# A change to a kernel

A Trainium2 kernel in Tile for eight cores. Each change is traced through the code before it is run; then its result is given, and at the end why.

## The inputs

From the reference program:

~~~python
kernel_name = 'mk_adj_preln_d2_adj_r2_cf1ab8'
~~~

The reference program's inputs, by name, type and shape, before any split over the cores:

~~~text
x: bfloat16 [4096, 128]
adj: bfloat16 [4096, 4096]
L0_gnn_W: bfloat16 [128, 128]
L0_gnn_a: bfloat16 [256, 1]
L1_gnn_v_node_feats: bfloat16 [4096, 128]
L1_gnn_uv_W1: bfloat16 [128, 128]
L1_gnn_uv_b1: bfloat16 [128]
L1_gnn_uv_W2: bfloat16 [128, 128]
L1_gnn_uv_b2: bfloat16 [128]
L1_gnn_uv_W3: bfloat16 [128, 128]
L1_gnn_uv_b3: bfloat16 [128]
L1_gnn_vu_W1: bfloat16 [128, 128]
L1_gnn_vu_b1: bfloat16 [128]
L1_gnn_vu_W2: bfloat16 [128, 128]
L1_gnn_vu_b2: bfloat16 [128]
L1_gnn_vu_W3: bfloat16 [128, 128]
L1_gnn_vu_b3: bfloat16 [128]
~~~

## The kernel

This version passes the check below.

~~~python
from concourse import mybir
from concourse.masks import make_identity
BF = mybir.dt.bfloat16
F32 = mybir.dt.float32
I32 = mybir.dt.int32
ALU = mybir.AluOpType
ACT = mybir.ActivationFunctionType
AX = mybir.AxisListType
ET = mybir.EngineType
C8 = ("core_a", "core_b", "hbm")
G8 = [list(range(8))]
NEG = -9.0e15
TOP = 30.0
HIGH = 68.0
LOW = -76.0
def input_shard_spec():
    return {"adj": (C8, None), "x": (C8, None)}
def kernel(tc, ins, outs):
    nc = tc.nc
    adj, x, out = ins["adj"], ins["x"], outs[0]
    PE, DVE, SC, PL, SP = nc.tensor, nc.vector, nc.scalar, nc.gpsimd, nc.sync
    with tc.sbuf_pool(name="cst", bufs=1) as cst, tc.sbuf_pool(name="l0", bufs=1) as l0, \
            tc.sbuf_pool(name="rot", bufs=2) as rot:
        ms = tc.manual_schedule()
        ms.__enter__()
        xs = cst.tile([128, 4, 128], BF, name="xs")
        SP.dma_start(out=xs[:], in_=x[:, :].rearrange("(p b) f -> p b f", p=128))
        W = cst.tile([128, 128], BF, name="W")
        SC.dma_start(out=W[:], in_=ins["L0_gnn_W"][:, :])
        a2 = cst.tile([128, 2], BF, name="a2")
        PL.dma_start(out=a2[:], in_=ins["L0_gnn_a"][:, :].rearrange("(c p) o -> p (c o)", p=128))
        av = adj[:, :].rearrange("(p b) j -> p b j", p=128)
        chunks = [rot.tile([128, 4, 512], BF, name=f"ch{R}", tag="ch", bufs=4) for R in range(4)]
        def load_chunk(R):
            SP.dma_start(out=chunks[R][:], in_=av[:, :, R * 512:(R + 1) * 512])
        for R in range(4):
            load_chunk(R)
        wt = {}
        for pre in ("uv", "vu"):
            for i in (1, 2, 3):
                wt[pre, i] = (cst.tile([128, 128], BF, name=f"{pre}W{i}"),
                              cst.tile([128, 1] if i < 3 else [128, 128], BF, name=f"{pre}b{i}"))
        def load_weights():
            for pre in ("uv", "vu"):
                for i in (1, 2, 3):
                    t, tb = wt[pre, i]
                    if (pre, i) == ("uv", 1):
                        PL.memset(t[0:1, 0:1], 0.0)
                    SP.dma_start(out=t[:], in_=ins[f"L1_gnn_{pre}_W{i}"][:, :])
                    bsrc = ins[f"L1_gnn_{pre}_b{i}"]
                    SP.dma_start(out=tb[:], in_=bsrc[:].rearrange("(p o) -> p o", o=1) if i < 3 else bsrc[:].rearrange("(o f) -> o f", o=1).to_broadcast([128, 128]))
        zeros = cst.tile([128, 512], BF, name="zeros")
        DVE.memset(zeros[:], 0.0)
        ones = cst.tile([1, 128], BF, name="ones")
        DVE.memset(ones[:], 1.0)
        tiny = cst.tile([1, 132], BF, name="tiny")
        DVE.memset(tiny[:], 0.0)
        DVE.memset(tiny[:, 128:129], 1e-37)
        onesc = cst.tile([128, 1], F32, name="onesc")
        DVE.memset(onesc[:], 1.0)
        warm = cst.tile([1, 128], BF, name="warm")
        SC.activation(warm[:], ones[:], ACT.Exp)
        mhalf = cst.tile([128, 4], F32, name="mhalf")
        DVE.memset(mhalf[:], -0.5)
        ident = cst.tile([128, 128], BF, name="ident")
        make_identity(nc, ident[:])
        ident32 = cst.tile([128, 128], F32, name="ident32")
        PL.tensor_copy(ident32[:], ident[:])
        nident = cst.tile([128, 128], BF, name="nident")
        PL.tensor_scalar(nident[:], ident[:], -1.0, None, op0=ALU.mult)
        onesr = cst.tile([1, 128], F32, name="onesr")
        PL.memset(onesr[:], 1.0)
        topr = cst.tile([1, 128], F32, name="topr")
        PL.memset(topr[:], TOP)
        AT = [l0.tile([128, 4, 512], BF, name=f"AT{R}") for R in range(8)]
        Mp = [rot.tile([128, 8, 512], BF, name=f"M{R}", tag="M", bufs=4) for R in range(4)]
        M = [Mp[R // 2][:, (R % 2) * 4:(R % 2) * 4 + 4, :] for R in range(8)]
        x1 = [cst.tile([128, 128], F32, name=f"x1_{b}") for b in range(4)]
        hwA = l0.tile([128, 8, 4, 128], BF, name="hwA")
        hws = [l0.tile([128, 4, 128], BF, name=f"hws{R}") for R in range(8)]
        sA = l0.tile([128, 8, 4, 2], BF, name="sA")
        s2A = l0.tile([128, 8, 4, 2], BF, name="s2A")
        fA = l0.tile([128, 8, 3], F32, name="fA")
        onesb = cst.tile([128, 1], BF, name="onesb")
        DVE.memset(onesb[:], 1.0)
        eA = l0.tile([128, 8, 4], F32, name="eA")
        e2A = l0.tile([128, 8, 4, 2], F32, name="e2A")
        uA = [[l0.tile([128, 8, 128], BF, name=f"uA{r}_{t}") for t in range(4)] for r in range(5)]
        oA = [l0.tile([128, 8, 2, 128], BF, name=f"oA{t}") for t in range(2)]
        pA = l0.tile([128, 8, 2], F32, name="pA")
        bufs = [pA, sA, s2A, fA, hwA, eA, e2A] + [t for row in uA for t in row] + oA
        cm = tc.collective(replica_groups=G8, shared_outs=[t[:] for t in bufs], sems=30)
        cc = cm.__enter__()
        def ln_stats(src, n):
            st = rot.tile([128, n, 6], F32, name="st", tag="st")
            mv = rot.tile([128, n, 2], F32, name="mv", tag="mv")
            rs = rot.tile([128, n], F32, name="rs", tag="rs")
            for b in range(n):
                DVE.bn_stats(st[:, b, :], src[:, b, :])
                DVE.bn_aggr(mv[:, b, :], st[:, b, :])
            PL.tensor_scalar(rs[:], mv[:, :, 1], 1e-5, None, op0=ALU.add)
            PL.tensor_tensor(out=rs[:], in0=rs[:], in1=mhalf[:, 0:n], op=ALU.pow)
            return mv, rs
        with tc.psum_pool(name="pe", bufs=1) as pse, tc.psum_pool(name="pt", bufs=4) as pst, \
                tc.psum_pool(name="pm", bufs=2) as psm:
            epx = pse.tile([128, 160], F32, name="epx")
            ep, mx = epx[:, 0:32].rearrange("p (b c) -> p b c", c=8), epx[:, 32:160]
            wu = psm.tile([128, 512], F32, name="wu", tag="wu", bufs=1)
            def warmup(n):
                for i in range(n):
                    PE.matmul(wu[:], zeros[:, 0:128], zeros[:], start=True, stop=True)
            warmup(5)
            PE.matmul(epx[:], zeros[:, 0:128], zeros[:, 0:160], start=True, stop=False, skip_group_check=True)
            mv, rs = ln_stats(xs, 4)
            wT_ps = psm.tile([128, 128], BF, name="wTps", tag="m")
            PE.transpose(wT_ps[:], W[:], ident[:])
            wT = l0.tile([128, 128], BF, name="wT")
            SC.copy(wT[:], wT_ps[:])
            w12_ps = psm.tile([128, 2, 128], F32, name="w12ps", tag="m")
            warmup(1)
            for c in range(2):
                PE.matmul(w12_ps[:, c, :], a2[:, c:c + 1].to_broadcast([128, 128]), wT[:], start=True, stop=True)
            warmup(3)
            w12 = l0.tile([128, 2, 128], F32, name="w12")
            SC.copy(w12[:], w12_ps[:])
            r32 = l0.tile([128, 4, 128], F32, name="r32")
            for b in range(4):
                DVE.tensor_scalar(r32[:, b, :], xs[:, b, :], mv[:, b, 0:1], 0.0, op0=ALU.subtract, op1=ALU.max)
            def scores(c, name):
                s_r = l0.tile([128, 4], F32, name="sr" + name)
                for b in range(4):
                    jk = rot.tile([128, 128], F32, name="jk", tag="jk")
                    DVE.tensor_tensor_reduce(out=jk[:], in0=r32[:, b, :], in1=w12[:, c, :], scale=1.0, scalar=0.0,
                                             op0=ALU.mult, op1=ALU.add, accum_out=s_r[:, b:b + 1])
                sx = l0.tile([128, 4, 2], BF, name="sx" + name)
                s32 = l0.tile([128, 4], F32, name="s32" + name)
                DVE.tensor_tensor(out=s32[:], in0=s_r[:], in1=rs[:], op=ALU.mult)
                DVE.tensor_tensor(out=sx[:, :, 0], in0=s_r[:], in1=rs[:], op=ALU.mult)
                DVE.tensor_tensor(out=sx[:, :, 1], in0=s32[:], in1=sx[:, :, 0], op=ALU.subtract)
                return sx
            sx = scores(0, "1")
            h = l0.tile([128, 4, 128], BF, name="h")
            def make_h(b):
                PL.tensor_scalar(h[:, b, :], r32[:, b, :], rs[:, b:b + 1], None, op0=ALU.mult)
            make_h(0)
            make_h(1)
            inc = cc.remote_dma_broadcast_einops(sA[:], sx[:], remote_sem=cc.sems[0], repeat="R p b f -> S p R b f")
            cc.wait_inc(cc.sems[0], inc, acquire=[sA[:]])
            make_h(2)
            make_h(3)
            ng = l0.tile([128, 8], F32, name="ng")
            def neg_act(R):
                jn = rot.tile([128, 4, 512], BF, name="jn", tag="jn2", bufs=2)
                SC.activation(jn[:], AT[R][:], ACT.Relu, scale=-1e30, accum_out=ng[:, R:R + 1])
            tpd = {}
            def trans_pe(R):
                tps = tpd[R] = []
                for t2 in range(4 if R == 7 else 2):
                    tp = pst.tile([128, 2, 512], BF, name="tp", tag="tp")
                    for tt in range(1 if R == 7 else 2):
                        t = t2 if R == 7 else t2 * 2 + tt
                        for b in range(4):
                            PE.transpose(tp[:, tt, b * 128:(b + 1) * 128], chunks[R][:, b, t:t + 509:4], ident[:])
                    tps.append(tp)
                if R < 4:
                    chunks.append(rot.tile([128, 4, 512], BF, name=f"ch{R + 4}", tag="ch", bufs=4))
                    if R == 0:
                        DVE.memset(chunks[4][0:1, 0, 0:2], 0.0)
                    load_chunk(R + 4)
            def trans_post(R):
                tps = tpd[R]
                lo, hi = slice(0, 2), slice(2, 4)
                if R == 7:
                    SC.activation(M[R][:, 2, :], tps[2][:, 0, :], ACT.Sign)
                    for t in (0, 1, 3):
                        DVE.tensor_scalar(M[R][:, t, :], tps[t][:, 0, :], 0.0, None, op0=ALU.is_gt)
                    return
                SC.copy(AT[R][:, lo, :], tps[0][:])
                if R == 6:
                    DVE.tensor_copy(AT[R][:, hi, :], tps[1][:])
                    SC.activation(M[R][:, 2, :], AT[R][:, 2, :], ACT.Sign)
                    DVE.tensor_scalar(M[R][:, lo, :], AT[R][:, lo, :], 0.0, None, op0=ALU.is_gt)
                    DVE.tensor_scalar(M[R][:, 3, :], AT[R][:, 3, :], 0.0, None, op0=ALU.is_gt)
                    return
                if R > 0:
                    DVE.tensor_copy(AT[R][:, hi, :], tps[1][:])
                else:
                    SC.copy(AT[R][:, hi, :], tps[1][:])
                for sl in (lo, hi):
                    DVE.tensor_scalar(M[R][:, sl, :], AT[R][:, sl, :], 0.0, None, op0=ALU.is_gt)
            def trans(R):
                trans_pe(R)
                trans_post(R)
            def epass(R):
                ts = (0, 1, 2, 3) if R < 6 else (0, 1, 3, 2) if R == 6 else (0, 1, 2, 3)
                for t in ts:
                    for b in range(4):
                        last = R == 7 and t == 3 and b == 3
                        PE.matmul(ep[:, b, 0:2], M[R][:, t, b * 128:(b + 1) * 128], sA[:, R, t, :], start=False, stop=last, skip_group_check=True)
            trans(0)
            PE.matmul(mx, onesr[:], topr[:], start=False, stop=False, skip_group_check=True)
            trans(1)
            trans(2)
            hT_ps = psm.tile([128, 4, 128], BF, name="hTps", tag="m")
            for b in range(4):
                PE.transpose(hT_ps[:, b, :], h[:, b, :], ident[:])
            hT = l0.tile([128, 4, 128], BF, name="hT")
            SC.copy(hT[:], hT_ps[:])
            epass(0)
            trans(3)
            epass(1)
            trans(4)
            hw_ps = psm.tile([128, 4, 128], F32, name="hwps", tag="m")
            for b in range(4):
                PE.matmul(hw_ps[:, b, :], hT[:, b, :], W[:], start=True, stop=True)
            hw = l0.tile([128, 4, 128], BF, name="hw")
            SC.copy(hw[:], hw_ps[:])
            inc = cc.remote_dma_broadcast_einops(hwA[:], hw[:], remote_sem=cc.sems[1], repeat="R p b f -> S p R b f")
            cc.wait_inc(cc.sems[1], inc, acquire=[hwA[:]])
            load_weights()
            epass(2)
            trans(5)
            epass(3)
            trans(6)
            epass(4)
            trans(7)
            epass(5)
            epass(6)
            epass(7)
            for t in (0, 1):
                DVE.tensor_copy(AT[7][:, t, :], tpd[7][t][:, 0, :])
            e0 = l0.tile([128, 4], F32, name="e0")
            DVE.tensor_reduce(out=e0[:], in_=ep[:, :, 0:2], axis=AX.X, op=ALU.add)
            e1 = l0.tile([128, 4], F32, name="e1")
            DVE.scalar_tensor_tensor(e1[:], e0[:], 0.2, e0[:], op0=ALU.mult, op1=ALU.max)
            inc = cc.remote_dma_broadcast_einops(eA[:], e1[:], remote_sem=cc.sems[2], repeat="R p b -> S p R b")
            cc.wait_inc(cc.sems[2], inc, acquire=[eA[:]])
            for t in (2, 3):
                SC.copy(AT[7][:, t, :], tpd[7][t][:, 0, :])
            warmup(3)
            pmax = l0.tile([128, 1], BF, name="pmax")
            DVE.tensor_reduce(out=pmax[:], in_=e1[:], axis=AX.X, op=ALU.max)
            PE.matmul(mx, pmax[:].to_broadcast([128, 128]), nident[:], start=False, stop=True, skip_group_check=True)
            nsh = l0.tile([128, 1], F32, name="nsh")
            DVE.tensor_reduce(out=nsh[:], in_=mx, axis=AX.X, op=ALU.min)
        with tc.psum_pool(name="px", bufs=1) as psx, tc.psum_pool(name="pq", bufs=3) as psq:
            fw = {p: {} for p in ("uv", "vu")}
            early = True
            def ev(name, shape, dt, ps, scale=None):
                t = cst.tile(shape, dt, name=name)
                if early:
                    SC.activation(t[:], ps[:], ACT.Copy, scale=1.0 if scale is None else scale)
                elif scale is None:
                    DVE.tensor_copy(t[:], ps[:])
                else:
                    DVE.tensor_scalar(t[:], ps[:], scale, None, op0=ALU.mult)
                return t
            def p_tr(p, i):
                ps = psq.tile([128, 128], BF, name="trps", tag="q")
                PE.transpose(ps[:], wt[p, i][0][:], ident[:])
                fw[p][f"W{i}T"] = ev(f"{p}W{i}T", [128, 128], BF, ps)
            def p_mm(p, key, lhsT, rhs, shape, dt=BF):
                ps = psq.tile(shape, F32, name="mmps", tag="q")
                PE.matmul(ps[:], lhsT, rhs, start=True, stop=True)
                fw[p][key] = ev(p + key, shape, dt, ps, 0.01)
            def p_c2(p):
                f = fw[p]
                p_mm(p, "c2a", wt[p, 2][0][:], wt[p, 1][1][:], [128, 1], F32)
                c2 = f["c2"] = cst.tile([128, 1], F32, name=p + "c2")
                DVE.tensor_tensor(out=c2[:], in0=f["c2a"][:], in1=wt[p, 2][1][:], op=ALU.add)
                f["b1s"] = cst.tile([128, 1], F32, name=p + "b1s")
                DVE.tensor_scalar(f["b1s"][:], wt[p, 1][1][:], 0.99, None, op0=ALU.mult)
            wu2 = psq.tile([128, 512], F32, name="wu2", tag="s", bufs=1)
            def warmup2(n):
                for i in range(n):
                    PE.matmul(wu2[:], zeros[:, 0:128], zeros[:], start=True, stop=True)
            def p_w12(p):
                p_mm(p, "W12", fw[p]["W1T"][:], wt[p, 2][0][:], [128, 128])
            prep = [(p_tr, "uv", 1), (p_tr, "vu", 1), (p_w12, "uv"), (p_c2, "uv"), (p_w12, "vu"), (p_c2, "vu")]
            def prep_step():
                if prep:
                    f, *a = prep.pop(0)
                    f(*a)
            w32 = l0.tile([128, 8, 4], F32, name="w32")
            SC.activation(w32[:], eA[:], ACT.Exp, bias=nsh[:])
            G = [psx.tile([128, 132], F32, name=f"G{b}", tag=f"X{b}") for b in range(4)]
            for b in range(4):
                PE.matmul(G[b][:], ones[:], tiny[:], start=True, stop=False, skip_group_check=True)
            prep_step()
            prep_step()
            warmup2(1)
            early = False
            w = l0.tile([128, 8, 4], BF, name="w")
            def hw_scale(k):
                R, t = k // 4, k % 4
                (DVE if k < 20 else PL).tensor_scalar(hws[R][:, t, :], hwA[:, R, t, :], w32[:, R, t:t + 1], None, op0=ALU.mult)
            for k in list(range(8)) + list(range(20, 32)):
                hw_scale(k)
            DVE.tensor_copy(w[:], w32[:])
            zf = l0.tile([128, 3], F32, name="zf")
            pm = l0.tile([128, 2], F32, name="pm")
            incs = {}
            def send(r, b, src):
                incs[r, b] = cc.remote_dma_broadcast_einops(uA[r][b][:], src[:], remote_sem=cc.sems[4 + 4 * r + b], repeat="R p f -> S p R f")
            def arrive(r, b):
                cc.wait_inc(cc.sems[4 + 4 * r + b], incs[r, b], acquire=[uA[r][b][:]])
            tl = {}
            def tail(b, between=()):
                rz = rot.tile([128, 1], F32, name="rz", tag="rz")
                mv = rot.tile([128, 2], F32, name="mvt", tag="mvt")
                st = rot.tile([128, 6], F32, name="stt", tag="stt")
                rst = rot.tile([128, 1], F32, name="rst", tag="rst")
                rl = rot.tile([128, 128], F32, name="rl", tag="rl")
                DVE.reciprocal(rz[:], G[b][:, 128:129])
                DVE.scalar_tensor_tensor(x1[b][:], G[b][:, 0:128], rz[:], xs[:, b, :], op0=ALU.mult, op1=ALU.add)
                for f in between:
                    f()
                DVE.bn_stats(st[:], x1[b][:])
                DVE.bn_aggr(mv[:], st[:])
                DVE.tensor_scalar(rst[:], mv[:, 1:2], 1e-5, None, op0=ALU.add)
                PL.tensor_tensor(out=rst[:], in0=rst[:], in1=mhalf[:, 0:1], op=ALU.pow)
                DVE.tensor_scalar(rl[:], x1[b][:], mv[:, 0:1], 0.0, op0=ALU.subtract, op1=ALU.max)
                tl[b] = rl, rst
            def tail_s(b, tag):
                rl, rst = tl[b]
                u = rot.tile([128, 128], BF, name="u0", tag=f"{tag}{b}")
                DVE.tensor_scalar(u[:], rl[:], rst[:], None, op0=ALU.mult)
                return u
            gi, zq, step = 0, [], 0
            def gmm(k, b):
                R, t = k // 4, k % 4
                bl = slice(b * 128, (b + 1) * 128)
                PE.matmul(G[b][:, 0:128], AT[R][:, t, bl], hws[R][:, t, :], start=False, stop=k == 31, skip_group_check=True)
                zq.append((k, b))
            def zmm(n):
                while zq and n > 0:
                    n -= 1
                    k, b = zq.pop(0)
                    R, t = k // 4, k % 4
                    PE.matmul(G[b][:, 128:129], M[R][:, t, b * 128:(b + 1) * 128], w[:, R, t:t + 1], start=False, stop=k == 31, skip_group_check=True)
            for R in range(8):
                neg_act(R)
            nk = 8
            for k in range(16):
                for b in range(4):
                    gmm(k, b)
                    if k >= 6:
                        zmm(1)
                while nk < min(20, 2 * k + 10):
                    hw_scale(nk)
                    nk += 1
                if k >= 5 and k % 2:
                    prep_step()
            DVE.tensor_reduce(out=pm[:, 0:1], in_=eA[:], axis=AX.XY, op=ALU.max)
            DVE.tensor_reduce(out=pm[:, 1:2], in_=eA[:], axis=AX.XY, op=ALU.min)
            DVE.tensor_scalar(zf[:, 0:1], pm[:, 0:1], nsh[:], HIGH, op0=ALU.add, op1=ALU.is_gt)
            DVE.tensor_scalar(zf[:, 1:2], pm[:, 1:2], nsh[:], LOW, op0=ALU.add, op1=ALU.is_lt)
            zold, zq = zq, []
            for b in range(4):
                zq += [v for v in zold if v[1] == b]
                for k in range(16, 32):
                    gmm(k, b)
                    zmm(2)
                    if k in (20, 26) and b < 3:
                        prep_step()
                zmm(99)
                tail(b, [lambda: send(0, b - 1, tail_s(b - 1, "un"))] if b else [])
            send(0, 3, tail_s(3, "un"))
            DVE.tensor_reduce(out=zf[:, 2:3], in_=ng[:], axis=AX.X, op=ALU.max)
            inc = cc.remote_dma_broadcast_einops(fA[:], zf[:], remote_sem=cc.sems[3], repeat="R p c -> S p R c")
            cc.wait_inc(cc.sems[3], inc, acquire=[fA[:]])
            fm = l0.tile([128, 1], F32, name="fm")
            DVE.tensor_reduce(out=fm[:], in_=fA[:], axis=AX.XY, op=ALU.max)
            flag = l0.tile([1, 1], I32, name="flag")
            def set_flag():
                fl_ps = psq.tile([1, 1], F32, name="flps", tag="s", bufs=1)
                PE.matmul(fl_ps[:], onesc[:], fm[:], start=True, stop=True)
                DVE.tensor_scalar(flag[:], fl_ps[:], 0.0, None, op0=ALU.is_gt)
            def send_slow(r, b, src):
                incs["slow", r, b] = cc.remote_dma_broadcast_einops(uA[r][b][:], src[:], remote_sem=cc.sems[14 + r], repeat="R p f -> S p R f")
            def arrive_slow(r):
                cc.wait_inc(cc.sems[14 + r], sum(incs["slow", r, b] for b in range(4)), acquire=[uA[r][b][:] for b in range(4)])
            X = [g[:, 0:128] for g in G]
            st = {}
            def unit(r, t, b, slow):
                S = st.setdefault((r, slow), dict(seen=[0] * 4, xb={}, p1={}, p2={}, arrived=set()))
                if t not in S["arrived"]:
                    S["arrived"].add(t)
                    if not slow:
                        arrive(r, t)
                if r == 4 and b == 3 and not slow:
                    last_unit(t, S["seen"][b])
                    S["seen"][b] += 8
                    return
                for R in range(8):
                    k = S["seen"][b]
                    PE.matmul(X[b], uA[r][t][:, R, :], AT[R][:, t, b * 128:(b + 1) * 128], start=k == 0, stop=k == 31)
                    S["seen"][b] += 1
                if k == 31:
                    S["xb"][b] = rot.tile([128, 128], BF, name="xb", tag=f"xb{b}")
                    DVE.tensor_copy(S["xb"][b][:], X[b])
            x3b = cst.tile([128, 128], F32, name="x3b")
            x3c = cst.tile([128, 128], F32, name="x3c")
            Xh = []
            def last_unit(t, k):
                if not Xh:
                    Xh.append(psq.tile([128, 64], F32, name="Xh", tag="s", bufs=1))
                    st[4, False]["xb"][3] = rot.tile([128, 128], BF, name="xb", tag="xb3")
                for hf in range(2):
                    dst = X[3][:, 0:64] if hf == 0 else Xh[0][:]
                    for R in range(8):
                        PE.matmul(dst, uA[4][t][:, R, :], AT[R][:, t, 384 + hf * 64:448 + hf * 64], start=k + R == 0, stop=k + R == 31)
                    if k == 24:
                        DVE.tensor_copy(st[4, False]["xb"][3][:, hf * 64:hf * 64 + 64], dst)
            def last_mlp(g):
                S = st[4, False]
                W1, W2, W3 = (wt["uv", i][0] for i in (1, 2, 3))
                f = fw["uv"]
                if g == 1:
                    S["p1"][3] = rot.tile([128, 128], BF, name="p1", tag="p13")
                elif g == 2:
                    S["p2"][3] = rot.tile([128, 128], BF, name="p2", tag="p23")
                    S["z2"] = rot.tile([128, 128], BF, name="z2", tag="z23")
                else:
                    S["un"] = rot.tile([128, 128], BF, name="un", tag="un3")
                for hf in range(2):
                    hs = slice(hf * 64, hf * 64 + 64)
                    xb, p1, p2 = S["xb"][3][:, hs], S["p1"][3][:, hs], S["p2"][3] if g > 1 else None
                    q = psq.tile([128, 128], F32, name=f"q{g}", tag="q")
                    if g == 1:
                        PE.matmul(q[:, 0:64], W1[:], xb, start=True, stop=True)
                        SC.activation(p1, q[:, 0:64], ACT.Relu, bias=f["b1s"][:], scale=0.99)
                    elif g == 2:
                        PE.matmul(q[:, 0:64], f["W12"][:], xb, start=True, stop=False)
                        PE.matmul(q[:, 0:64], W2[:], p1, start=False, stop=True)
                        z2 = S["z2"][:, hs]
                        SC.activation(z2, q[:, 0:64], ACT.Identity, bias=f["c2"][:])
                        DVE.scalar_tensor_tensor(p2[:, hs], z2, 0.01, z2, op0=ALU.mult, op1=ALU.max)
                    else:
                        PE.matmul(q[0:64 + hf * 64, :], p2[:, 0:64 + hf * 64], W3[:], start=True, stop=True)
                        za = rot.tile([128, 128], F32, name="za", tag="z33")
                        zb = rot.tile([128, 128], F32, name="zb", tag="z32")
                        DVE.tensor_tensor(out=za[hs, :], in0=q[hs, :], in1=x3b[hs, :], op=ALU.add)
                        DVE.scalar_tensor_tensor(zb[hs, :], q[hs, :], 0.01, x3c[hs, :], op0=ALU.mult, op1=ALU.add)
                        DVE.tensor_tensor(out=S["un"][hs, :], in0=za[hs, :], in1=zb[hs, :], op=ALU.max)
                        incs[5, 3, hf] = cc.remote_dma_broadcast_einops(oA[1][hs, :, 1, :], S["un"][hs, :], remote_sem=cc.sems[27 + 2 * hf],
                                                                        repeat="R p f -> S p R f")
            def mlp(r, g, b, slow):
                S = st[r, slow]
                if r == 4 and b == 3 and not slow:
                    return last_mlp(g)
                p = "uv" if r % 2 == 0 else "vu"
                W1, W2, W3 = (wt[p, i][0] for i in (1, 2, 3))
                f = fw[p]
                xb, p1, p2 = S["xb"], S["p1"], S["p2"]
                q = psq.tile([128, 128], F32, name=f"q{g}", tag="q")
                if g == 1:
                    PE.matmul(q[:], W1[:], xb[b][:], start=True, stop=True)
                    p1[b] = rot.tile([128, 128], BF, name="p1", tag=f"p1{b}")
                    SC.activation(p1[b][:], q[:], ACT.Relu, bias=f["b1s"][:], scale=0.99)
                elif g == 2:
                    PE.matmul(q[:], f["W12"][:], xb[b][:], start=True, stop=False)
                    PE.matmul(q[:], W2[:], p1[b][:], start=False, stop=True)
                    z2 = rot.tile([128, 128], BF, name="z2", tag=f"z2{b}")
                    SC.activation(z2[:], q[:], ACT.Identity, bias=f["c2"][:])
                    p2[b] = rot.tile([128, 128], BF, name="p2", tag=f"p2{b}")
                    DVE.scalar_tensor_tensor(p2[b][:], z2[:], 0.01, z2[:], op0=ALU.mult, op1=ALU.max)
                else:
                    PE.matmul(q[:], p2[b][:], W3[:], start=True, stop=True)
                    z3 = rot.tile([128, 128], F32, name="z3", tag=f"z3{b}")
                    un = rot.tile([128, 128], BF, name="un", tag=f"un{b}")
                    DVE.tensor_tensor(out=z3[:], in0=q[:], in1=wt[p, 3][1][:], op=ALU.add)
                    if r < 4:
                        DVE.scalar_tensor_tensor(un[:], z3[:], 0.01, z3[:], op0=ALU.mult, op1=ALU.max)
                        (send_slow if slow else send)(r + 1, b, un)
                    else:
                        DVE.scalar_tensor_tensor(z3[:], z3[:], 0.01, z3[:], op0=ALU.mult, op1=ALU.max)
                        DVE.tensor_tensor(out=un[:], in0=z3[:], in1=x1[b][:], op=ALU.add)
                        incs[5, b] = cc.remote_dma_broadcast_einops(oA[b // 2][:, :, b % 2, :], un[:], remote_sem=cc.sems[24] if slow else cc.sems[24 + b],
                                                                    repeat="R p f -> S p R f")
            SEQ = (
                "001 002 003 010 013 023 021 011 031 012 0m11 033 0m21 032 0m13 0m31 022 0m23 000 020 0m12 030 0m33 0m22 112 0m10 110 0m32 0m20 111 "
                "113 0m30 133 132 130 120 122 100 123 1m10 102 1m20 103 1m12 121 1m30 1m13 101 131 1m22 1m23 1m11 1m32 1m21 202 1m33 200 1m31 203 "
                "201 221 222 231 211 232 2m11 212 2m21 210 2m12 230 2m31 220 213 2m22 2m10 223 233 2m32 2m20 311 2m13 310 2m30 2m23 313 312 2m33 "
                "322 321 323 301 303 333 330 3m13 331 3m23 320 3m11 300 3m33 3m21 332 3m10 302 3m31 3m20 3m12 3m30 3m22 431 432 3m32 430 412 411 "
                "401 402 421 422 4m11 410 4m12 4m21 400 4m22 420 4m31 413 4m32 4m10 423 4m20 403 433 4m30 4m13 4m23 4m33 ").split()
            CUT = 24
            def play(a, b):
                for i in range(a, b):
                    v = SEQ[i]
                    if i == 9:
                        set_flag()
                    if i == 12:
                        cond.append(nc.values_load(flag[:], engines=(ET.PE, ET.DVE, ET.Activation, ET.Pool, ET.SP), min_val=0, max_val=1))
                    if v[1] == "m":
                        mlp(int(v[0]), int(v[2]), int(v[3]), False)
                    else:
                        unit(int(v[0]), int(v[1]), int(v[2]), False)
            def slow_round(r):
                arrive_slow(r)
                for b in range(4):
                    for t in range(4):
                        unit(r, t, b, True)
                for g in (1, 2, 3):
                    for b in range(4):
                        mlp(r, g, b, True)
            cond = []
            play(0, CUT)
            ov = out[:, :].rearrange("(r p b) f -> p r b f", r=8, p=128)
            def store(b0, b1):
                SP.dma_start(out=ov[:, :, b0:b1, :], in_=oA[b0 // 2][:, :, b0 % 2:b0 % 2 + b1 - b0, :])
            with tc.If(cond[0] > 0, preferred_fallthrough_block=False) as cmp:
                sx2 = scores(1, "2")
                inc = cc.remote_dma_broadcast_einops(s2A[:], sx2[:], remote_sem=cc.sems[12], repeat="R p b f -> S p R b f")
                cc.wait_inc(cc.sems[12], inc, acquire=[s2A[:]])
                en = psq.tile([128, 4, 8], F32, name="en", tag="q")
                PE.matmul(en[:].rearrange("p b c -> p (b c)"), zeros[:, 0:128], zeros[:, 0:32], start=True, stop=False, skip_group_check=True)
                for R in range(8):
                    N = rot.tile([128, 4, 512], BF, name="N", tag="N", bufs=2)
                    Mr = rot.tile([128, 4, 512], BF, name="Mr", tag="jn2", bufs=2)
                    DVE.tensor_scalar(N[:], AT[R][:], 0.0, None, op0=ALU.is_lt)
                    DVE.tensor_scalar(Mr[:], AT[R][:], 0.0, None, op0=ALU.is_gt)
                    for t in range(4):
                        for b in range(4):
                            bl = slice(b * 128, (b + 1) * 128)
                            for o, m, sv in ((0, N, sA), (2, N, s2A), (4, Mr, s2A), (6, Mr, sA)):
                                PE.matmul(en[:, b, o:o + 2], m[:, t, bl], sv[:, R, t, :], start=False,
                                          stop=(R == 7 and t == 3 and b == 3 and o == 6), skip_group_check=True)
                en0 = rot.tile([128, 4, 4], F32, name="en0", tag="en0", bufs=1)
                DVE.tensor_reduce(out=en0[:], in_=en[:].rearrange("p b (c h) -> p b c h", h=2), axis=AX.X, op=ALU.add)
                en1 = rot.tile([128, 4, 2], F32, name="en1", tag="en1", bufs=1)
                DVE.tensor_tensor(out=en1[:, :, 0], in0=en0[:, :, 3], in1=en0[:, :, 1], op=ALU.add)
                DVE.tensor_tensor(out=en1[:, :, 1], in0=en0[:, :, 0], in1=en0[:, :, 2], op=ALU.add)
                e2 = rot.tile([128, 4, 2], F32, name="e2", tag="e2", bufs=1)
                DVE.scalar_tensor_tensor(e2[:], en1[:], 0.2, en1[:], op0=ALU.mult, op1=ALU.max)
                inc = cc.remote_dma_broadcast_einops(e2A[:], e2[:], remote_sem=cc.sems[13], repeat="R p b c -> S p R b c")
                cc.wait_inc(cc.sems[13], inc, acquire=[e2A[:]])
                def score(R):
                    c = rot.tile([128, 4, 512], F32, name="c", tag="M", bufs=4)
                    q = rot.tile([128, 4, 512], F32, name="q", tag="M", bufs=4)
                    DVE.tensor_scalar(c[:], AT[R][:], 0.0, NEG, op0=ALU.is_equal, op1=ALU.mult)
                    for i, op in ((0, ALU.is_gt), (1, ALU.is_lt)):
                        DVE.scalar_tensor_tensor(q[:], AT[R][:], 0.0, e2A[:, R, :, i:i + 1].to_broadcast([128, 4, 512]), op0=op, op1=ALU.mult)
                        DVE.tensor_tensor(out=c[:], in0=c[:], in1=q[:], op=ALU.add)
                    return c, q
                mm = rot.tile([128, 2, 512], F32, name="mm", tag="mm", bufs=1)
                for R in range(8):
                    c, q = score(R)
                    DVE.tensor_reduce(out=q[:, 0, :], in_=c[:].rearrange("p t i -> p i t"), axis=AX.X, op=ALU.max)
                    if R == 0:
                        DVE.tensor_copy(mm[:, 0, :], q[:, 0, :])
                    else:
                        DVE.tensor_tensor(out=mm[:, 0, :], in0=mm[:, 0, :], in1=q[:, 0, :], op=ALU.max)
                mc = rot.tile([128, 4], F32, name="mc", tag="mc", bufs=1)
                ones32 = rot.tile([128, 128], F32, name="ones32", tag="ones32", bufs=1)
                DVE.memset(ones32[:], 1.0)
                for b in range(4):
                    bl = slice(b * 128, (b + 1) * 128)
                    mt = psq.tile([128, 128], F32, name="mt", tag="q")
                    PE.transpose(mt[:], mm[:, 0, bl], ident32[:])
                    DVE.tensor_reduce(out=mc[:, b:b + 1], in_=mt[:], axis=AX.X, op=ALU.max)
                    dg = rot.tile([128, 128], F32, name="dg", tag="dg", bufs=1)
                    DVE.tensor_scalar(dg[:], ident32[:], mc[:, b:b + 1], None, op0=ALU.mult)
                    mb_ps = psq.tile([128, 128], F32, name="mbps", tag="q")
                    PE.matmul(mb_ps[:], ones32[:], dg[:], start=True, stop=True)
                    DVE.tensor_copy(mm[:, 1, bl], mb_ps[:])
                for b in range(4):
                    PE.matmul(G[b][:], ones[:], tiny[:], start=True, stop=False, skip_group_check=True)
                for R in range(8):
                    c, q = score(R)
                    DVE.tensor_tensor(out=c[:], in0=c[:], in1=mm[:, 1:2, :].to_broadcast([128, 4, 512]), op=ALU.subtract)
                    E = rot.tile([128, 4, 512], BF, name="E", tag="N", bufs=2)
                    P = rot.tile([128, 4, 512], BF, name="P", tag="jn2", bufs=2)
                    SC.activation(E[:], c[:], ACT.Exp)
                    DVE.tensor_tensor(out=P[:], in0=E[:], in1=AT[R][:], op=ALU.mult)
                    for t in range(4):
                        for b in range(4):
                            bl = slice(b * 128, (b + 1) * 128)
                            k = R * 4 + t
                            PE.matmul(G[b][:, 0:128], P[:, t, bl], hwA[:, R, t, :], start=False, stop=k == 31, skip_group_check=True)
                            PE.matmul(G[b][:, 128:129], E[:, t, bl], onesb[:], start=False, stop=k == 31, skip_group_check=True)
                for b in range(4):
                    tail(b)
                    send_slow(0, b, tail_s(b, "us"))
                for r in range(5):
                    slow_round(r)
                cc.wait_inc(cc.sems[24], sum(incs[5, b] for b in range(4)), acquire=[o[:] for o in oA])
                store(0, 2)
                store(2, 4)
            with cmp.Else():
                inc = cc.remote_dma_broadcast_einops(pA[:], zf[:, 0:2], remote_sem=cc.sems[28], repeat="R p c -> S p R c")
                cc.wait_inc(cc.sems[28], inc, acquire=[pA[:]])
                mid = next(i for i, v in enumerate(SEQ) if v[0] == "2") + 14
                play(CUT, mid)
                PL.tensor_tensor(out=x3b[:], in0=x1[3][:], in1=wt["uv", 3][1][:], op=ALU.add)
                PL.tensor_scalar(x3c[:], wt["uv", 3][1][:], 0.01, None, op0=ALU.mult)
                PL.tensor_tensor(out=x3c[:], in0=x3c[:], in1=x1[3][:], op=ALU.add)
                play(mid, len(SEQ))
                for b in range(2):
                    cc.wait_inc(cc.sems[24 + b], incs[5, b], acquire=[oA[0][:, :, b, :]])
                for hf in range(2):
                    ps = slice(hf * 64, hf * 64 + 64)
                    SP.dma_start(out=ov[ps, :, 0:2, :], in_=oA[0][ps, :, :, :])
                cc.wait_inc(cc.sems[26], incs[5, 2], acquire=[oA[1][:, :, 0, :]])
                for hf in range(2):
                    ps = slice(hf * 64, hf * 64 + 64)
                    cc.wait_inc(cc.sems[27 + 2 * hf], incs[5, 3, hf], acquire=[oA[1][ps, :, 1, :]])
                    SP.dma_start(out=ov[ps, :, 2:4, :], in_=oA[1][ps, :, :, :])
            cm.__exit__(None, None, None)
            ms.__exit__(None, None, None)
~~~

## The check

Each version is built for the chip and then run in the instruction-level simulator with its race detector on. The run must end, and the outputs must be finite and agree with the reference within bounds. A version can fail by a data race, a semaphore race, a deadlock, NaN or inf, wrong values, a read of memory that it has not written, or a refusal by the build. The simulator fills memory that was never written with NaN and refuses most reads of bytes that still belong to an earlier tile. Tile gives a tile its slot at its first write; tiles of one tag take their slots in the order in which the code first writes them, while other ready work may be reordered; a deadlock over slots is found when the kernel is built.

## Change 1, to the kernel above

~~~diff
--- before.py
+++ after.py
@@ -484,7 +484,7 @@
                 "201 221 222 231 211 232 2m11 212 2m21 210 2m12 230 2m31 220 213 2m22 2m10 223 233 2m32 2m20 311 2m13 310 2m30 2m23 313 312 2m33 "
                 "322 321 323 301 303 333 330 3m13 331 3m23 320 3m11 300 3m33 3m21 332 3m10 302 3m31 3m20 3m12 3m30 3m22 431 432 3m32 430 412 411 "
                 "401 402 421 422 4m11 410 4m12 4m21 400 4m22 420 4m31 413 4m32 4m10 423 4m20 403 433 4m30 4m13 4m23 4m33 ").split()
-            CUT = 24
+            CUT = 14
             def play(a, b):
                 for i in range(a, b):
                     v = SEQ[i]
~~~

### Trace

1. Single hunk: `CUT = 24` becomes `CUT = 14`. `play(0, CUT)` runs before `tc.If`, and `play(CUT, mid)` runs in the Else. Ten SEQ entries, indices 14 to 23, move into the Else: 0m13, 0m31, 022, 0m23, 000, 020, 0m12, 030, 0m33, 0m22. Touched: PSUM X[0] and X[2], tag `q`, rot tags xb/p1/z2/p2/z3/un, and the sends on sems 9 and 11. No shape changes.

2. Indices: 0:001, 1:002, 2:003, 3:010, 4:013, 5:023, 6:021, 7:011, 8:031, 9:012, 10:0m11, 11:033, 12:0m21, 13:032. Is `cond[0]` still filled before the If? `if i == 9: set_flag()` and `if i == 12: cond.append(...)` both fire inside range(0, 14). That closes: flag is computed and loaded before `tc.If(cond[0] > 0...)`.

3. Round 0 state at the cut. Column b=1 has t=0,2,1,3, so seen is 32 and xb1 is written. b=3 has t=0,1,2,3, so xb3 is written. b=2 has t=0,1,3, seen 24. b=0 has t=1 only, seen 8. All four `arrive(0, t)` calls occurred (001, 010, 023, 031), so no round 0 wait moves into a branch.

4. Do the open sums in X[0] and X[2] survive to the Else? Trip 022 there issues k=24..31 with `start=k == 0` false and stop at 31; 000, 020, 030 carry b=0 from 8 to 31. The Else path issues no other matmul into those banks first: G0..G3 are four single-buffer tags, and PSUM tiles pad to a bank, so `q` (3) and `s` (1) fill the other four. The Trainium skill's PSUM page says a `first_mm` matmul clears bits only in its own bank and quadrants, so the q-tile starts leave X alone. The sums continue on set bits.

5. Does tracing the slow branch first disturb Python state? `st.setdefault((r, slow), ...)` keys it apart, so seen for (0, False) keeps 8, 32, 24, 32. `incs[5, b]` is set by the slow branch and set again by the fast round 4 before the Else waits; `incs["slow", ...]` has its own keys. The slow branch's `G[b]` start with `skip_group_check=True`, followed by its stops, sits between the open group and its continuation in trace order only; at run time one branch executes. Whether a builder check follows groups through untaken code is not printed.

6. Tiles alive across the If: xb3 (read by 0m13 and 0m23) and p2[1] (read by 0m31). Could slow rounds starve on tags `xb3` or `p21`? Each has two slots, one held, and slow tiles are used up within their round by `mlp`, so one slot cycles. With CUT at 24, xb0 and p2[2] crossed the branch in exactly this form, so the shape is not new. xb1's last read, 0m21, is before the cut. No q tile crosses.

7. Sends: 0m31 and 0m33 call `send(1, 1)` and `send(1, 3)`, formerly before the If and now in the Else. Is each issued before its wait? 0m31 is index 15; the first t=1 use in round 1 is 112 at 24. 0m33 at 22 and 0m22 at 23 precede the t=3 unit 133, and 0m32 precedes 122. Every `incs[1, b]` exists before `arrive(1, b)`. Can cores block one another? Each Else begins with the pA broadcast, then waits; that broadcast depends only on zf, so all cores pass.

8. Slow branch hazards: remote `send_slow(0, b)` overwrites uA[0]. A peer sends only after sems 13 is met, which needs this core's e2, made from `en` matmuls queued on PE behind the round 0 reads; the skill's TensorE page has matmuls start and complete in program order. Removing the early round 1 sends leaves no stray traffic on sems 9 and 11 there. Slow use of sems 12 to 18 overlaps only fast rounds 2 and 3, which are Else-only.

9. fw entries: two prep_steps early, then k=5,7,...,15 exhaust the six entries, so W12, c2 and b1s exist before either part. `mid` lies far beyond 14, and play(14, mid) skips nothing.

10. Weighing: no fault found. The riskiest access is the continuation of X[0] across the branch, closed by `start=k == 0` with the kept `S["seen"][b]` and the untouched G bank. The residue is an unseen builder check on groups. The forecast is that the version passes.

Verdict before the run: it passes the check (chance of passing: 84 in 100).

### Result

The version passed the check.

## Why change 1 passed

A near version failed with a data race:

~~~text
concourse.bass_interp.WorkerRaceCondition: Worker process crashed during simulation: 1 (exit code 1), 2 (exit code 1), 3 (exit code 1), 4 (exit code 1), 5 (exit code 1), 6 (exit code 1), 7 (exit code 1)
Worker 1 raised bass_rust.RaceCondition: Multi-core race on uA1_1_194: prior op issued by core 0, current op issued by core 0 (detected on core 0)
WRITE(uA1_1_194) without proper synchronization with prior op WRITE(uA1_1_194) that updates collective_9_88 to 2, but this WRITE only waited on collective_9_88 >= 0.
[cut]
~~~

From that version to this one:

~~~diff
--- before.py
+++ after.py
@@ -13,5 +13,5 @@
 TOP = 30.0
 HIGH = 68.0
-LOW = 1e9
+LOW = -76.0
 def input_shard_spec():
     return {"adj": (C8, None), "x": (C8, None)}
@@ -485,5 +485,5 @@
                 "322 321 323 301 303 333 330 3m13 331 3m23 320 3m11 300 3m33 3m21 332 3m10 302 3m31 3m20 3m12 3m30 3m22 431 432 3m32 430 412 411 "
                 "401 402 421 422 4m11 410 4m12 4m21 400 4m22 420 4m31 413 4m32 4m10 423 4m20 403 433 4m30 4m13 4m23 4m33 ").split()
-            CUT = 24
+            CUT = 14
             def play(a, b):
                 for i in range(a, b):
~~~

Moving `CUT` to 14 could most easily have broken the half-finished round 0 sums. They hold: `start=k == 0` reads the kept `S["seen"][b]` (8 for X[0], 24 for X[2]), and the Else writes nothing else into those banks first.

The near version shows what an early cut also keeps out. There `LOW = 1e9` makes the test `pm[:, 1:2] + nsh < LOW` true, so the slow arm runs. With `CUT = 24`, 0m31 and 0m33 (indices 15 and 22) call `send(1, 1)` and `send(1, 3)` before the If, on `cc.sems[9]` and `cc.sems[11]`. Their `arrive` stands in the Else. `wait_inc` announces a count that later users of the acquired buffer must meet, so with it in the Else the slow arm has no wait for semaphore 9 ahead of `send_slow(1, 1, ...)`. `send_slow(1, 1, ...)` rewrites `uA[1][1]` unordered: the message's write that "only waited on collective_9_88 >= 0".

With `CUT = 14` no round 1 send precedes the If, which removes that pair from the code. `LOW = -76.0` also keeps this input likely out of the slow arm, as in the passing kernel, where the same early sends stand. No run shown is known to take the slow arm with `CUT = 14`.

On a chip. No chip run of this version is shown, and a pass in the simulator leaves that open.

The trace in hindsight. The forecast was right. Steps 3 and 4 decided it, and step 8 touched the near version's fault with "no stray traffic on sems 9 and 11", without saying that the slow arm rewrites the same uA[1] buffers.

Step 5 says `incs[5, b]` is "set again by the fast round 4". That holds for b = 0, 1, 2; for b = 3 `last_mlp` sets `incs[5, 3, hf]`, which the Else uses. Step 7 says "Each Else begins with the pA broadcast, then waits"; that `wait_inc` executes nothing and pA has no later reader, so nothing in the Else blocks on it; the count is waited for only at the kernel's end.

Step 5's open doubt about a builder check on groups is settled by the pass. Step 8's view of the slow arm likely stays untested.

To carry over. When work moves across a runtime If, list the remote sends issued before it and check that, for each arm which rewrites their target, the receiving core waits for their semaphore, in the arm or before the If, and the core that sends the rewrite first waits for something the receiving core sends behind that wait, as with sems 13 in step 8; a pass on inputs that take the other arm does not test this.
